# A change to a kernel

A Trainium2 kernel in raw Bass. Each change is traced through the code before it is run; then its result is given, and at the end why.

## The inputs

From the reference program:

~~~python
kernel_name = 'mk_early_fusion_d1_tok_img768_r4_a2e494'
~~~

The reference program's inputs, by name, type and shape:

~~~text
x: float32 [64, 1, 96, 96]
txt: float32 [64, 128, 192]
L0_tok_W: float32 [192, 256]
L0_attn_ln_g: float32 [192]
L0_attn_ln_b: float32 [192]
L0_attn_W_qkv: float32 [192, 576]
L0_attn_b_qkv: float32 [576]
L0_attn_qn_g: float32 [16]
L0_attn_qn_b: float32 [16]
L0_attn_kn_g: float32 [16]
L0_attn_kn_b: float32 [16]
L0_attn_W_proj: float32 [192, 192]
L0_attn_b_proj: float32 [192]
L0_ffn_gumbel_weights: float32 [3]
L0_ffn_n1l_g: float32 [192]
L0_ffn_n1l_b: float32 [192]
L0_ffn_n1s_g: float32 [192]
L0_ffn_n1s_b: float32 [192]
L0_ffn_w_qkv: float32 [192, 576]
L0_ffn_w_proj: float32 [192, 192]
L0_ffn_b_proj: float32 [192]
L0_ffn_n2l_g: float32 [192]
L0_ffn_n2l_b: float32 [192]
L0_ffn_n2s_g: float32 [192]
L0_ffn_n2s_b: float32 [192]
L0_ffn_w_fc1: float32 [192, 768]
L0_ffn_b_fc1: float32 [768]
L0_ffn_w_fc2: float32 [768, 192]
L0_ffn_b_fc2: float32 [192]
~~~

## The kernel

This version passes the check below. Parts that the changes do not touch are left out, as marked.

~~~python
from contextlib import ExitStack
import concourse.bass as bass
from concourse import mybir
F32 = mybir.dt.float32
F16 = mybir.dt.float16
ALU = mybir.AluOpType
ACT = mybir.ActivationFunctionType
AX_X = mybir.AxisListType.X
BATCH = 64
IMG = 36
TXT = 128
SEQ = IMG + TXT
D = 192
H = 12
HD = D // H
# ... lines 16 to 18 left out
PAIRS = BATCH // 2
LARGE = PAIRS // 2
KEEP = (D, D // 2, D // 3)
P = 128
C = 3
# ... lines 24 to 26 left out
LO = D - P
BLK = 64
NPT = H // 2
HG = 3
NHG = H // HG
TILES = C * NHG
WS = 64.0
# ... lines 34 to 38 left out
def at(n, per, k):
    if isinstance(n, int):
        return n * per + k
    j, off = n
    return j * (2 * per) + (off * per + k)
def later(n, k):
    return not isinstance(n, int) or n >= k
def build(nc, a):
    ctx = ExitStack()
    with ctx:
        def sb(name, shape, dt=F32):
            return ctx.enter_context(nc.sbuf_tensor(name, shape, dt))
        def sem(name):
            return ctx.enter_context(nc.semaphore(name))
        def sems(name):
            return [sem(f"{name}{i}") for i in range(2)]
        h1_dram = nc.dram_tensor("h1_scratch", [PAIRS, P, C * D], F32, kind="Internal").ap()
        x2_dram = nc.dram_tensor("x2_scratch", [PAIRS, P, C * D], F32, kind="Internal").ap()
        bank = [ctx.enter_context(nc.psum_tensor(f"bank{i}", [P, 512], F32)) for i in range(8)]
        SM = [bank[0], bank[1]]
# ... lines 59 to 64 stand in the diff
            return half(TP[b])[:, 0:NPT * SEQ].rearrange("p (t s) -> p t s", t=NPT)
        idf = sb("idf", [P, P])
        idh = sb("idh", [P, P], F16)
        ones = sb("ones", [P, P])
        neghalf = sb("neghalf", [P, 72])
        tokw = sb("tokw", [P, 2, D])
        w_qkv = {k: sb(f"w_qkv_{k}", [P, 4, 3 * D], F16) for k in ("A", "L", "S")}
        w_prj = {k: sb(f"w_prj_{k}", [P, 4, D], F16) for k in ("A", "L", "S")}
        w_fc1 = {k: sb(f"w_fc1_{k}", [P, 4, HID], F16) for k in ("L", "S")}
        w_fc2 = [sb(f"w_fc2_{i}", [P, NHT, k]) for i, k in enumerate((D,) + KEEP)]
        b_qkv = {k: sb(f"b_qkv_{k}", [P, 3 * D]) for k in ("A", "L", "S")}
        b_prj = {k: sb(f"b_prj_{k}", [P, D]) for k in ("A", "L", "S")}
# ... lines 77 to 83 left out
        hin = [sb(f"hin{i}", [P, C, D]) for i in range(2)]
# ... lines 85 to 89 left out
        xn = sb("xn", [P, C, D])
        xs = sb("xs", [P, C, 3 * P], F16)
        xt = sb("xt", [P, C, 3, P], F16)
        resx = [sb(f"resx{i}", [P, C, D]) for i in range(2)]
        resb = [sb(f"resb{i}", [P, C, D]) for i in range(2)]
        qk = sb("qk", [P, 2, C, D])
# ... lines 96 to 101 stand in the diff
        kT = sb("kT", [P, NPT, 2 * SEQ], F16)
        v1 = [sb(f"v1_{i}", [P, C, H, 32]) for i in range(2)]
        negmax = sb("negmax", [P, C, H])
        probs = sb("probs", [P, C, H, SEQ])
        oT = sb("oT", [P, 3, C, P])
        rden = sb("rden", [P, C, H])
        on = sb("on", [P, C, D])
        os_ = sb("os_", [P, C, 3 * P], F16)
        ou = sb("ou", [P, C, 3, P], F16)
# ... lines 111 to 132 left out
        s_tokin, s_hin = sems("tokens_loaded"), sems("h1_loaded")
        s_tokmm, s_toksb = sem("tok_multiplied"), sem("tok_copied")
        s_stats, s_aggr, s_ve, s_rstd = sem("stats"), sem("aggr"), sem("var_eps"), sem("rstd")
        s_xn, s_resx, s_resb = sem("xn_ready"), sem("resx_ready"), sem("resb_ready")
# ... lines 137 to 142 stand in the diff
        s_sc, s_mx = sem("scores_for_max"), sem("max_taken")
        s_mh, s_ml = sem("max_hi"), sem("max_lo")
        s_qmpe, s_qm = sem("shifted_q_transposed"), sem("shifted_qT_ready")
        s_st, s_ex = sem("scores_for_exp"), sem("exp_done")
        s_otpe, s_ot = sem("pv_multiplied"), sem("oT_copied")
        s_onpe, s_rden, s_on = sem("o_transposed"), sem("denominators"), sem("o_normed")
        s_ohi, s_olo, s_oupe, s_ou = sem("o_hi"), sem("o_lo"), sem("ou_transposed"), sem("ou_ready")
        s_ype, s_y = sem("proj_multiplied"), sem("attention_added")
        s_stored = sems("attention_stored")
        s_mx2, s_mh1 = sems("mlp_x2_loaded"), sems("mlp_h1_loaded")
        m_stats, m_aggr, m_ve, m_rstd = sem("m_stats"), sem("m_aggr"), sem("m_var_eps"), sem("m_rstd")
        m_xn, m_hi, m_lo, m_tpe, m_t = sem("m_xn"), sem("m_hi"), sem("m_lo"), sem("m_transposed"), sem("mT_ready")
        m_r1, m_res = sem("m_res_half"), sem("m_res")
# ... lines 156 to 182 stand in the diff
            base = 0 if k == "A" else PAIRS
            return n - base if isinstance(n, int) else n[0] * 2 + (n[1] - base)
        def run_mlp(eng, mstep):
# ... lines 186 to 195 left out
        def at_parity(n, per):
            return per * (n // 2 + 1) if isinstance(n, int) else n[0] * per + per * (n[1] // 2 + 1)
# ... lines 198 to 208 left out
        def _(sp):
# ... lines 210 to 233 left out
            for i, (g, b) in enumerate((("attn_qn_g", "attn_qn_b"), ("attn_kn_g", "attn_kn_b"))):
                load(tmpw[:, 1, 32 * i:32 * i + HD], a[g].partition_broadcast(P))
                load(tmpw[:, 1, 32 * i + HD:32 * i + 2 * HD], a[b].partition_broadcast(P))
            def index(p):
# ... lines 238 to 243 stand in the diff
                    sp.dma_start(hin[u][:, 0:2, :], txt).then_inc(s_tokin[u], 16)
# ... lines 245 to 268 stand in the diff
                p = index(m if isinstance(m, int) else m[0] * 2 + m[1])
                for dst, src, s in ((x2in, x2_dram, s_mx2), (h1in, h1_dram, s_mh1)):
                    sp.dma_start(dst[u][:, :, :].rearrange("p c d -> p (c d)"),
# ... lines 272 to 289 left out
        def _(pool):
# ... lines 291 to 308 left out
            pool.wait_ge(s_idm, 3)
            nc.gpsimd.memset(ks[:, :, 2 * HD:2 * HD + 2], 1.0)
            for t in v1:
# ... lines 312 to 346 stand in the diff
            def mres(m, u, k):
                for s in (s_mx2, s_mh1):
                    pool.wait_ge(s[u], at_parity(m, 16))
# ... lines 350 to 357 left out
            def mstep(m, u, kb, kf):
                if kf:
                    mfront(plus(m, 1), 1 - u)
                mres(m, u, kb)
            mfront(0, 0)
# ... lines 363 to 389 stand in the diff
                    act.wait_ge(s_qk, at(n, C, C))
                if later(n, 1):
                    act.wait_ge(s_ktpe, at(plus(n, -1), 2, 2))
                src = qk[:, 1, :, :].rearrange("p c (h d) -> p (c h) d", h=H).unsqueeze(2)
                nc.scalar.activation(ks[:, :, 0:2 * HD].rearrange("p g (r d) -> p g r d", r=2),
                                     src.to_broadcast([P, C * H, 2, HD]), ACT.Copy).then_inc(s_khi, 1)
                if later(n, 1):
                    act.wait_ge(s_qmpe, at(plus(n, -1), 2, 2))
                src = qk[:, 0, :, :].rearrange("p c (h d) -> p (c h) d", h=H).unsqueeze(2)
# ... lines 399 to 459 stand in the diff
                    act.wait_ge(m_tpe, at(plus(m, -1), 2, 2))
                nc.scalar.activation(xs[:, :, 0:D], xn[:, :, :], ACT.Copy).then_inc(m_hi, 1)
# ... lines 462 to 478 left out
        def _(dve):
# ... lines 480 to 554 left out
            def norm_stats(n, h, s_st, s_ag, s_v, lanes):
# ... lines 556 to 562 left out
                for lane, (mul, add) in enumerate(lanes):
                    V.tensor_scalar(ve[:, lane, :], mv[:, :, 1], mul, add, ALU.mult, ALU.add).then_inc(s_v, 1)
            def lows(n, src, dst, s_hi, s_lo):
                dve.wait_ge(s_hi, at(n, 1, 1))
                V.tensor_tensor(dst[:, :, D:2 * P], src[:, :, P:D], dst[:, :, P:D],
# ... lines 568 to 580 stand in the diff
                for c in range(C):
# ... lines 582 to 625 stand in the diff
                V.tensor_tensor(qk[:, :, :, :], qk[:, :, :, :],
                                gains[:, :, :].unsqueeze(2).to_broadcast([P, 2, C, D]),
                                ALU.mult).then_inc(s_qkg, 1)
                dve.wait_ge(s_qkg, at(n, 1, 1))
# ... lines 630 to 636 stand in the diff
                                ALU.subtract).then_inc(s_klo, 1)
                dve.wait_ge(s_qhi, at(n, 1, 1))
                V.scalar_tensor_tensor(out=qs[:, :, HD:2 * HD],
# ... lines 640 to 650 stand in the diff
                    rows = P if c < 2 else IMG_END
                    dve.wait_ge(s_sc, at(n, TILES, t + 1))
                    V.tensor_reduce(out=negmax[0:rows, c, heads_of(g)],
                                    in_=SM[t % 2][0:rows, 0:HG * SEQ].rearrange("p (h s) -> p h s", h=HG),
                                    op=ALU.max, axis=AX_X, negate=True).then_inc(s_mx, 1)
            def shift(n):
                dve.wait_ge(s_mx, at(n, TILES, TILES))
                nm = negmax[:, :, :].rearrange("p c h -> p (c h)")
# ... lines 659 to 727 stand in the diff
                dve.wait_ge(m_rstd, at(m, 1, 1))
                if later(m, 1):
# ... lines 730 to 759 left out
        def _(pe):
# ... lines 761 to 782 left out
            def split_product(out, lhs, w, cols):
                for i, (t, slot) in enumerate(((0, 0), (0, 1), (2, 0), (1, 2), (1, 3))):
                    last = mm(out, lhs[:, t, :], w[:, slot, cols], start=i == 0, stop=i == 4)
                return last
# ... lines 787 to 794 left out
            def transposes_heads(src, s_inc, before):
                for b in range(2):
                    before(b)
                    r = IMG_AT[b]
                    for t in range(NPT):
                        tr(half(TP[b])[:, t * SEQ:t * SEQ + TXT],
                           src[:, H * b + 2 * t:H * b + 2 * t + 2, :].rearrange("p a k -> p (a k)"), idh[:, :])
                    for t in range(NPT):
                        last = tr(half(TP[b])[:, t * SEQ + TXT:(t + 1) * SEQ],
# ... lines 804 to 862 stand in the diff
                        r = BLK * (h % 2)
                        cols = slice(i * SEQ, (i + 1) * SEQ)
                        for b in ((c,) if c < 2 else (0, 1)):
# ... lines 866 to 868 left out
                                m = IMG_END
                            q = 0 if c < 2 else IMG_AT[b]
# ... lines 871 to 958 stand in the diff
                def before(i):
                    if later(m, 1):
                        pe.wait_ge(m_t, at(plus(m, -1), 2, 2))
# ... lines 962 to 1042 left out
~~~

## The check

Each version is built for the chip and then run in the instruction-level simulator with its race detector on. The run must end, and the outputs must be finite and agree with the reference within bounds. A version can fail by a data race, a semaphore race, a deadlock, NaN or inf, wrong values, a read of memory that it has not written, or a refusal by the build. The simulator fills memory that was never written with NaN and refuses most reads of bytes that still belong to an earlier tile.

## Change 1, to the kernel above

~~~diff
--- before.py
+++ after.py
@@ -59,6 +59,10 @@
         SE = [bank[2], bank[3]]
         TP = [bank[4], bank[5]]
         G0, G1 = bank[6], bank[7]
+        QK_BANK = (G0, G1, G0)
+        V_BANK = ((G1, 0), (G1, D), (G0, 0))
+        O_BANK = (SE[0], SE[1], SE[0])
+        Y_BANK = ((SE[1], 0), (SE[1], D), (SE[0], 0))
         def half(b):
             return b[:, :].bitcast(F16)
         def item(b):
@@ -96,6 +100,7 @@
         sq = sb("sq", [P, 2, C, D])
         hvar = sb("hvar", [P, 72])
         hrstd = sb("hrstd", [P, 72])
+        newton = sb("newton", [P, 72])
         qs = sb("qs", [P, C * H, BLK], F16)
         ks = sb("ks", [P, C * H, BLK], F16)
         qT = sb("qT", [P, NPT, 2 * SEQ], F16)
@@ -137,6 +142,7 @@
         s_xhi, s_xlo, s_xtpe, s_xt = sem("x_hi"), sem("x_lo"), sem("x_transposed"), sem("xT_ready")
         s_qkmm, s_qk, s_vmm, s_v = sem("qk_multiplied"), sem("qk_copied"), sem("v_multiplied"), sem("v_copied")
         s_sq, s_hvar, s_hve, s_hrstd = sem("qk_squared"), sem("head_var"), sem("head_var_eps"), sem("head_rstd")
+        s_hln, s_newton = sem("head_log"), sem("head_rstd_refined")
         s_qkn, s_qkg, s_qkb = sem("qk_normed"), sem("qk_gained"), sem("qk_shifted")
         s_qhi, s_khi, s_qlo, s_klo, s_mz = sem("q_hi"), sem("k_hi"), sem("q_lo"), sem("k_lo"), sem("shift_cleared")
         s_ktpe, s_kt, s_qtpe, s_qt = sem("k_transposed"), sem("kT_ready"), sem("q_transposed"), sem("qT_ready")
@@ -156,27 +162,27 @@
         m_f1, m_g, m_f2, m_y = sem("fc1_multiplied"), sem("gelu_done"), sem("fc2_multiplied"), sem("mlp_added")
         s_out = sems("output_stored")
         block = ctx.enter_context(nc.Block())
+        UNITS = 2 * PAIRS
         def kind(n):
+            if not 0 <= n < UNITS:
+                return None
             return "A" if n < PAIRS else "L" if n < PAIRS + LARGE else "S"
-        def run_steps(eng, front, step):
-            front(0, 0, "A")
-            n = 0
-            last = 2 * PAIRS - 1
-            while n <= last:
+        def run_steps(eng, step):
+            n = -2
+            while n <= UNITS:
+                kinds = [kind(n + i) for i in (-1, 0, 1, 2)]
                 end = n
-                while end < last and kind(end + 1) == kind(n):
+                while [kind(end + i) for i in (-1, 0, 1, 2)] == kinds:
                     end += 1
-                for _ in range(2 if n == 0 else 0):
-                    step(n, n % 2, kind(n), kind(n + 1))
+                pairs = (end - n) // 2
+                if n < 2 or n % 2 or pairs < 2:
+                    step(n, n % 2, *kinds)
                     n += 1
-                pairs = (end - n) // 2
-                with eng.Fori(n // 2, n // 2 + pairs) as j:
-                    for u in range(2):
-                        step((j, u), u, kind(n), kind(n))
-                n += 2 * pairs
-                while n <= end:
-                    step(n, n % 2, kind(n), kind(n + 1) if n < last else None)
-                    n += 1
+                else:
+                    with eng.Fori(n // 2, n // 2 + pairs) as j:
+                        for u in range(2):
+                            step((j, u), u, *kinds)
+                    n += 2 * pairs
         def plus(n, k):
             return n + k if isinstance(n, int) else (n[0], n[1] + k)
         def pair_of(n, k):
@@ -238,6 +244,8 @@
                 return p if isinstance(p, int) else sp.snap(p)
             def load_unit(n, u, k):
                 p = index(pair_of(n, k))
+                if later(n, 2):
+                    sp.wait_ge(s_resb, at(plus(n, -2), 1, 1))
                 if k == "A":
                     txt = a["txt"].rearrange("(q b) t d -> q t b d", b=2)[bass.ds(p, 1), :, :, :]\
                         .rearrange("q t b d -> t (q b) d")
@@ -245,24 +253,21 @@
                     xp = a["patches"][bass.ds(p, 1), :, :, :].rearrange("o p t n -> p (o t) n")
                     sp.dma_start(patches[u][:, :, :], xp).then_inc(s_tokin[u], 16)
                 else:
-                    sp.wait_ge(s_stored[u], stored_count(n, u))
                     src = h1_dram[bass.ds(p, 1), :, :].rearrange("o p f -> p (o f)")
                     sp.dma_start(hin[u][:, :, :].rearrange("p c d -> p (c d)"), src).then_inc(s_hin[u], 16)
-            def stored_count(n, u):
-                return 16 * (n // 2 + 1 - PAIRS // 2) if isinstance(n, int) else \
-                    n[0] * 16 + 16 * (n[1] // 2 + 1 - PAIRS // 2)
-            def front(n, u, k):
-                load_unit(n, u, k)
-            def step(n, u, kb, kf):
-                if kf:
-                    load_unit(plus(n, 1), 1 - u, kf)
-                p = index(pair_of(n, kb))
-                sp.wait_ge(s_y, at(n, 3, 3))
-                dst = h1_dram if kb == "A" else x2_dram
+            def store_unit(n, u, k):
+                p = index(pair_of(n, k))
+                sp.wait_ge(s_y, at(n, C, C))
+                dst = h1_dram if k == "A" else x2_dram
                 sp.dma_start(dst[bass.ds(p, 1), :, :].rearrange("o p f -> p (o f)"),
                              outb[u][:, :, :].rearrange("p c d -> p (c d)")).then_inc(s_stored[u], 16)
+            def step(n, u, ko, kb, kf, kp):
+                if kp:
+                    load_unit(plus(n, 2), u, kp)
+                if ko:
+                    store_unit(plus(n, -1), 1 - u, ko)
             sp.wait_ge(s_zero, 1)
-            run_steps(sp, front, step)
+            run_steps(sp, step)
             for u in range(2):
                 sp.wait_ge(s_stored[u], 16 * PAIRS)
             def mload(m, u):
@@ -312,35 +317,36 @@
                 last = nc.gpsimd.memset(t[:, :, :, HD:HD + 1], 1.0)
             last.then_inc(s_zero, 1)
             pool.wait_ge(s_zero, 1)
-            def front(n, u, k):
+            def power(n):
                 pool.wait_ge(s_ve, at(n, 2, 2))
                 nc.gpsimd.tensor_tensor(rstd[:, :, :], ve[:, :, :],
                                         neghalf[:, 0:2 * C].rearrange("p (a c) -> p a c", a=2),
                                         ALU.pow).then_inc(s_rstd, 1)
+            def residual(n, u, k):
+                pool.wait_ge(s_xn, at(n, C, C))
                 if k == "A":
+                    pool.wait_ge(s_tokin[u], at_parity(n, 32))
                     pool.wait_ge(s_toksb, at(n, 1, 1))
-                    pool.wait_ge(s_tokin[u], at_parity(n, 32))
-                    base = hin[u]
                 else:
                     pool.wait_ge(s_resx, resx_count(n))
-                    base = resx[u]
                 if later(n, 2):
-                    pool.wait_ge(s_y, at(plus(n, -2), 3, 3))
-                nc.gpsimd.tensor_tensor(resb[u][:, :, :], base[:, :, :],
+                    pool.wait_ge(s_y, at(plus(n, -2), C, C))
+                nc.gpsimd.tensor_tensor(resb[u][:, :, :], (hin if k == "A" else resx)[u][:, :, :],
                                         b_prj[k][:, :].unsqueeze(1).to_broadcast([P, C, D]),
                                         ALU.add).then_inc(s_resb, 1)
-                if k == "A":
-                    pool.wait_ge(s_hve, at(n, 1, 1))
-                    nc.gpsimd.tensor_tensor(hrstd[:, :], hvar[:, :], neghalf[:, :], ALU.pow).then_inc(s_hrstd, 1)
+            def clear_shift(n):
                 if later(n, 1):
                     pool.wait_ge(s_qmpe, at(plus(n, -1), 2, 2))
                 zero = zeros[:, 0:1].unsqueeze(2).to_broadcast([P, C * H, 2])
                 nc.gpsimd.tensor_tensor(qs[:, :, 2 * HD:2 * HD + 2], zero, zero, ALU.add).then_inc(s_mz, 1)
-            def step(n, u, kb, kf):
-                if kf:
-                    front(plus(n, 1), 1 - u, kf)
+            def step(n, u, ko, kb, kf, kp):
+                if kf:
+                    residual(plus(n, 1), 1 - u, kf)
+                    clear_shift(plus(n, 1))
+                if kp:
+                    power(plus(n, 2))
             pool.wait_ge(s_wv, SETUP_STEPS)
-            run_steps(pool, front, step)
+            run_steps(pool, step)
             def mfront(m, u):
                 pool.wait_ge(m_ve, at(m, 1, 1))
                 nc.gpsimd.tensor_tensor(rstd[:, 0, :], ve[:, 0, :], neghalf[:, 0:C], ALU.pow).then_inc(m_rstd, 1)
@@ -363,27 +369,37 @@
             run_mlp(pool, mstep)
         @block.scalar
         def _(act):
-            def front_tok(n, u, k):
+            def tok_copy(n, u, k):
                 if k != "A":
                     return
                 act.wait_ge(s_tokmm, at(n, 1, 1))
                 if later(n, 2):
-                    act.wait_ge(s_y, at(plus(n, -2), 3, 3))
+                    act.wait_ge(s_xn, at(plus(n, -2), C, C))
+                    act.wait_ge(s_resb, at(plus(n, -2), 1, 1))
                 nc.scalar.activation(hin[u][0:IMG_END, 2, :], G1[0:IMG_END, 0:D], ACT.Copy).then_inc(s_toksb, 1)
-            def front_x(n, u, k):
+            def x_high(n):
                 act.wait_ge(s_xn, at(n, C, C))
                 if later(n, 1):
                     act.wait_ge(s_xtpe, at(plus(n, -1), 2, 2))
                 nc.scalar.activation(xs[:, :, 0:D], xn[:, :, :], ACT.Copy).then_inc(s_xhi, 1)
-                act.wait_ge(s_xtpe, at(n, 2, 2))
-                nc.scalar.activation(xt[:, 2, :, :].rearrange("p t n -> p (t n)"), half(TP[1])[:, 0:3 * P],
-                                     ACT.Copy).then_inc(s_xt, 1)
-            def front_sq(n, u, k):
+            def rows_copy(n, dst, s_pe, s_done, i):
+                c0, cn = ((0, 2), (2, 1))[i]
+                act.wait_ge(s_pe, at(n, 2, i + 1))
+                nc.scalar.activation(dst[:, c0:c0 + cn, :, :].rearrange("p c t n -> p (c t n)"),
+                                     half(TP[i])[:, 0:3 * cn * P], ACT.Copy).then_inc(s_done, 1)
+            def qk_square(n, k):
                 if k != "A":
                     return
                 act.wait_ge(s_qk, at(n, C, C))
                 nc.scalar.activation(sq[:, :, :, :], qk[:, :, :, :], ACT.Square).then_inc(s_sq, 1)
-            def front_hi(n, u, k):
+            def head_power(n, k):
+                if k != "A":
+                    return
+                act.wait_ge(s_hve, at(n, 1, 1))
+                nc.scalar.activation(hrstd[:, :], hvar[:, :], ACT.Ln).then_inc(s_hln, 1)
+                act.wait_ge(s_hln, at(n, 1, 1))
+                nc.scalar.activation(hrstd[:, :], hrstd[:, :], ACT.Exp, scale=-0.5).then_inc(s_hrstd, 1)
+            def qk_high(n, k):
                 if k == "A":
                     act.wait_ge(s_qkb, at(n, 1, 1))
                 else:
@@ -399,61 +415,65 @@
                 dst = qs[:, :, :].rearrange("p g (r d) -> p g r d", d=HD)[:, :, 0:4:3, :]
                 nc.scalar.activation(dst, src.to_broadcast([P, C * H, 2, HD]), ACT.Copy,
                                      scale=SCALE).then_inc(s_qhi, 1)
-            def front_t(n, u, k):
-                act.wait_ge(s_ktpe, at(n, 2, 2))
-                nc.scalar.activation(kT[:, :, SEQ:2 * SEQ], item(1), ACT.Copy).then_inc(s_kt, 1)
-                act.wait_ge(s_qtpe, at(n, 2, 2))
-                nc.scalar.activation(qT[:, :, SEQ:2 * SEQ], item(1), ACT.Copy).then_inc(s_qt, 1)
-            def exps(n):
-                act.wait_ge(s_qmpe, at(n, 2, 2))
-                nc.scalar.activation(qT[:, :, SEQ:2 * SEQ], item(1), ACT.Copy).then_inc(s_qm, 1)
-                for t in range(TILES):
+            def heads_copy(n, dst, s_pe, s_done):
+                act.wait_ge(s_pe, at(n, 2, 2))
+                nc.scalar.activation(dst[:, :, SEQ:2 * SEQ], item(1), ACT.Copy).then_inc(s_done, 1)
+            def exps(n, tiles):
+                for t in tiles:
                     c, g = divmod(t, NHG)
                     rows = P if c < 2 else IMG_END
                     act.wait_ge(s_st, at(n, TILES, t + 1))
-                    if t == 0:
-                        if later(n, 1):
-                            act.wait_ge(s_otpe, at(plus(n, -1), 2, 2))
+                    if t == 0 and later(n, 1):
+                        act.wait_ge(s_otpe, at(plus(n, -1), 2, 2))
                     nc.scalar.activation(probs[0:rows, c, heads_of(g), :],
                                          SE[t % 2][0:rows, 0:HG * SEQ].rearrange("p (h s) -> p h s", h=HG),
                                          ACT.Exp).then_inc(s_ex, 1)
-            def outs(n):
-                for b, bk in enumerate((G1, G0)):
+            def o_copy(n):
+                for b in range(2):
                     act.wait_ge(s_otpe, at(n, 2, b + 1))
-                    if b == 0:
-                        if later(n, 1):
-                            act.wait_ge(s_onpe, at(plus(n, -1), 3, 3))
-                    o = bk[:, 0:3 * SEQ].rearrange("p (g s) -> p g s", g=3)
+                    if b == 0 and later(n, 1):
+                        act.wait_ge(s_onpe, at(plus(n, -1), C, C))
+                    o = SM[b][:, 0:3 * SEQ].rearrange("p (g s) -> p g s", g=3)
                     nc.scalar.activation(oT[:, :, b, :], o[:, :, 0:TXT], ACT.Copy).then_inc(s_ot, 1)
                     nc.scalar.activation(oT[:, :, 2, IMG_AT[b]:IMG_AT[b] + IMG], o[:, :, TXT:SEQ],
                                          ACT.Copy).then_inc(s_ot, 1)
-                act.wait_ge(s_on, at(n, 3, 3))
+            def o_high(n):
+                act.wait_ge(s_on, at(n, C, C))
                 if later(n, 1):
                     act.wait_ge(s_oupe, at(plus(n, -1), 2, 2))
                 nc.scalar.activation(os_[:, :, 0:D], on[:, :, :], ACT.Copy).then_inc(s_ohi, 1)
-                act.wait_ge(s_oupe, at(n, 2, 2))
-                nc.scalar.activation(ou[:, 2, :, :].rearrange("p t n -> p (t n)"), half(TP[1])[:, 0:3 * P],
-                                     ACT.Copy).then_inc(s_ou, 1)
-            def front(n, u, k):
-                front_tok(n, u, k)
-                front_x(n, u, k)
-                front_sq(n, u, k)
-                front_hi(n, u, k)
-                front_t(n, u, k)
-            def step(n, u, kb, kf):
-                nx, v = plus(n, 1), 1 - u
-                if kf:
-                    front_tok(nx, v, kf)
-                    front_x(nx, v, kf)
-                    front_sq(nx, v, kf)
-                exps(n)
-                if kf:
-                    front_hi(nx, v, kf)
-                outs(n)
-                if kf:
-                    front_t(nx, v, kf)
+            def step(n, u, ko, kb, kf, kp):
+                prev, nx, n2 = plus(n, -1), plus(n, 1), plus(n, 2)
+                if kf:
+                    rows_copy(nx, xt, s_xtpe, s_xt, 0)
+                    rows_copy(nx, xt, s_xtpe, s_xt, 1)
+                if ko:
+                    o_high(prev)
+                    rows_copy(prev, ou, s_oupe, s_ou, 0)
+                    rows_copy(prev, ou, s_oupe, s_ou, 1)
+                if kf:
+                    qk_square(nx, kf)
+                if kb:
+                    heads_copy(n, qT, s_qmpe, s_qm)
+                    exps(n, range(0, 4))
+                if kf:
+                    head_power(nx, kf)
+                if kb:
+                    exps(n, range(4, TILES))
+                if kf:
+                    qk_high(nx, kf)
+                if kp:
+                    tok_copy(n2, u, kp)
+                if kb:
+                    o_copy(n)
+                if kf:
+                    heads_copy(nx, kT, s_ktpe, s_kt)
+                if kp:
+                    x_high(n2)
+                if kf:
+                    heads_copy(nx, qT, s_qtpe, s_qt)
             act.wait_ge(s_wv, SETUP_STEPS)
-            run_steps(act, front, step)
+            run_steps(act, step)
             def mfront(m, u):
                 act.wait_ge(m_xn, at(m, C, C))
                 if later(m, 1):
@@ -568,13 +588,14 @@
                                 ALU.subtract).then_inc(s_lo, 1)
                 V.tensor_tensor(dst[:, :, 2 * P:3 * P], src[:, :, 0:P], dst[:, :, 0:P],
                                 ALU.subtract).then_inc(s_lo, 1)
-            def front_x(n, u, k):
+            def x_stats(n, u, k):
                 if k == "A":
                     dve.wait_ge(s_tokin[u], at_parity(n, 32))
                     dve.wait_ge(s_toksb, at(n, 1, 1))
                 else:
                     dve.wait_ge(s_hin[u], hin_count(n))
                 norm_stats(n, hin[u], s_stats, s_aggr, s_ve, ((1.0 + EPS, EPS * EPS), (1.0, EPS)))
+            def x_norm(n, u, k):
                 dve.wait_ge(s_rstd, at(n, 1, 1))
                 if later(n, 1):
                     dve.wait_ge(s_xhi, at(plus(n, -1), 1, 1))
@@ -582,44 +603,51 @@
                     V.tensor_scalar(xn[:, c, :], hin[u][:, c, :], mv[:, c, 0:1], rstd[:, 0, c:c + 1],
                                     ALU.subtract, ALU.mult).then_inc(s_xn, 1)
                 if k != "A":
+                    dve.wait_ge(s_resb, at(plus(n, -2), 1, 1))
                     for c in range(C):
                         V.tensor_scalar(resx[u][:, c, :], hin[u][:, c, :], mv[:, c, 0:1], rstd[:, 1, c:c + 1],
                                         ALU.subtract, ALU.mult).then_inc(s_resx, 1)
                 dve.wait_ge(s_xn, at(n, C, C))
-                lows(n, xn, xs, s_xhi, s_xlo)
-                dve.wait_ge(s_xtpe, at(n, 2, 1))
-                V.tensor_copy(xt[:, 0:2, :, :].rearrange("p c t n -> p (c t n)"),
-                              half(TP[0])[:, 0:6 * P]).then_inc(s_xt, 1)
-            def front_qk(n, u, k, c):
+            def qk_copy(n, k, c):
                 dve.wait_ge(s_qkmm, at(n, C, c + 1))
-                if c == 0:
-                    if later(n, 1):
-                        dve.wait_ge(s_qhi, at(plus(n, -1), 1, 1))
+                if c == 0 and later(n, 1):
+                    dve.wait_ge(s_qhi, at(plus(n, -1), 1, 1))
                 V.scalar_tensor_tensor(out=qk[:, :, c, :],
-                                       in0=G0[:, 0:2 * D].rearrange("p (a d) -> p a d", a=2), scalar=1.0 / WS,
+                                       in0=QK_BANK[c][:, 0:2 * D].rearrange("p (a d) -> p a d", a=2),
+                                       scalar=1.0 / WS,
                                        in1=b_qkv[k][:, 0:2 * D].rearrange("p (a d) -> p a d", a=2),
                                        op0=ALU.mult, op1=ALU.add).then_inc(s_qk, 1)
-            def front_v(n, u, k):
-                for c in range(C):
+            def v_copy(n, u, k, chunks):
+                for c in chunks:
+                    bk, o = V_BANK[c]
                     dve.wait_ge(s_vmm, at(n, 2, 1 if c < 2 else 2))
-                    o = 0 if c != 1 else D
-                    if c == 0:
-                        if later(n, 2):
-                            dve.wait_ge(s_otpe, at(plus(n, -2), 2, 2))
+                    if c == 0 and later(n, 2):
+                        dve.wait_ge(s_otpe, at(plus(n, -2), 2, 2))
                     V.scalar_tensor_tensor(out=v1[u][:, c, :, 0:HD],
-                                           in0=G1[:, o:o + D].rearrange("p (h d) -> p h d", h=H), scalar=1.0 / WS,
+                                           in0=bk[:, o:o + D].rearrange("p (h d) -> p h d", h=H), scalar=1.0 / WS,
                                            in1=b_qkv[k][:, 2 * D:3 * D].rearrange("p (h d) -> p h d", h=H),
                                            op0=ALU.mult, op1=ALU.add).then_inc(s_v, 1)
-            def front_norm(n, u, k):
+            def head_variance(n, k):
                 if k != "A":
                     return
-                heads = qk[:, :, :, :].rearrange("p a c (h d) -> p (a c h) d", h=H)
                 dve.wait_ge(s_sq, at(n, 1, 1))
                 V.tensor_reduce(out=hvar[:, :], in_=sq[:, :, :, :].rearrange("p a c (h d) -> p (a c h) d", h=H),
                                 op=ALU.add, axis=AX_X).then_inc(s_hvar, 1)
                 dve.wait_ge(s_hvar, at(n, 1, 1))
                 V.tensor_scalar(hvar[:, :], hvar[:, :], 1.0 / HD, EPS, ALU.mult, ALU.add).then_inc(s_hve, 1)
+            def head_norm(n, k):
+                if k != "A":
+                    return
+                heads = qk[:, :, :, :].rearrange("p a c (h d) -> p (a c h) d", h=H)
                 dve.wait_ge(s_hrstd, at(n, 1, 1))
+                V.scalar_tensor_tensor(out=newton[:, :], in0=hrstd[:, :], scalar=-0.5, in1=hrstd[:, :],
+                                       op0=ALU.mult, op1=ALU.mult).then_inc(s_newton, 1)
+                dve.wait_ge(s_newton, at(n, 3, 1))
+                V.tensor_tensor(newton[:, :], newton[:, :], hvar[:, :], ALU.mult).then_inc(s_newton, 1)
+                dve.wait_ge(s_newton, at(n, 3, 2))
+                V.scalar_tensor_tensor(out=hrstd[:, :], in0=newton[:, :], scalar=1.5, in1=hrstd[:, :],
+                                       op0=ALU.add, op1=ALU.mult).then_inc(s_newton, 1)
+                dve.wait_ge(s_newton, at(n, 3, 3))
                 V.tensor_tensor(heads, heads, hrstd[:, :].unsqueeze(2).to_broadcast([P, 72, HD]),
                                 ALU.mult).then_inc(s_qkn, 1)
                 dve.wait_ge(s_qkn, at(n, 1, 1))
@@ -630,7 +658,7 @@
                 V.tensor_tensor(qk[:, :, :, :], qk[:, :, :, :],
                                 shifts[:, :, :].unsqueeze(2).to_broadcast([P, 2, C, D]),
                                 ALU.add).then_inc(s_qkb, 1)
-            def front_lo(n, u, k):
+            def qk_low(n):
                 dve.wait_ge(s_khi, at(n, 1, 1))
                 V.tensor_tensor(ks[:, :, 3 * HD:4 * HD],
                                 qk[:, 1, :, :].rearrange("p c (h d) -> p (c h) d", h=H), ks[:, :, 0:HD],
@@ -640,11 +668,9 @@
                                        in0=qk[:, 0, :, :].rearrange("p c (h d) -> p (c h) d", h=H),
                                        scalar=SCALE, in1=qs[:, :, 0:HD], op0=ALU.mult,
                                        op1=ALU.subtract).then_inc(s_qlo, 1)
-            def front_t(n, u, k):
-                dve.wait_ge(s_ktpe, at(n, 2, 1))
-                V.tensor_copy(kT[:, :, 0:SEQ], item(0)).then_inc(s_kt, 1)
-                dve.wait_ge(s_qtpe, at(n, 2, 1))
-                V.tensor_copy(qT[:, :, 0:SEQ], item(0)).then_inc(s_qt, 1)
+            def heads_copy(n, dst, s_pe, s_done):
+                dve.wait_ge(s_pe, at(n, 2, 1))
+                V.tensor_copy(dst[:, :, 0:SEQ], item(0)).then_inc(s_done, 1)
             def maxes(n, tiles):
                 for t in tiles:
                     c, g = divmod(t, NHG)
@@ -659,69 +685,79 @@
                 V.tensor_copy(qs[:, :, 2 * HD], nm).then_inc(s_mh, 1)
                 dve.wait_ge(s_mh, at(n, 1, 1))
                 V.tensor_tensor(qs[:, :, 2 * HD + 1], nm, qs[:, :, 2 * HD], ALU.subtract).then_inc(s_ml, 1)
-                dve.wait_ge(s_qmpe, at(n, 2, 1))
-                V.tensor_copy(qT[:, :, 0:SEQ], item(0)).then_inc(s_qm, 1)
-            def outs(n, u):
-                for c in range(C):
-                    bk = (G1, G0)[c % 2]
-                    o = bk[:, 0:3 * P].rearrange("p (h e) -> p h e", h=H)
-                    dve.wait_ge(s_onpe, at(n, C, c + 1))
-                    V.reciprocal(rden[:, c, :], o[:, :, HD]).then_inc(s_rden, 1)
-                    dve.wait_ge(s_rden, at(n, C, c + 1))
-                    if c == 0:
-                        if later(n, 1):
-                            dve.wait_ge(s_ohi, at(plus(n, -1), 1, 1))
-                    V.tensor_tensor(on[:, c, :].rearrange("p (h d) -> p h d", h=H), o[:, :, 0:HD],
-                                    rden[:, c, :].unsqueeze(2).to_broadcast([P, H, HD]),
-                                    ALU.mult).then_inc(s_on, 1)
-                dve.wait_ge(s_on, at(n, C, C))
-                lows(n, on, os_, s_ohi, s_olo)
-                dve.wait_ge(s_oupe, at(n, 2, 1))
-                V.tensor_copy(ou[:, 0:2, :, :].rearrange("p c t n -> p (c t n)"),
-                              half(TP[0])[:, 0:6 * P]).then_inc(s_ou, 1)
+            def o_norm(n, c):
+                o = O_BANK[c][:, 0:3 * P].rearrange("p (h e) -> p h e", h=H)
+                dve.wait_ge(s_onpe, at(n, C, c + 1))
+                V.reciprocal(rden[:, c, :], o[:, :, HD]).then_inc(s_rden, 1)
+                dve.wait_ge(s_rden, at(n, C, c + 1))
+                if c == 0 and later(n, 1):
+                    dve.wait_ge(s_ohi, at(plus(n, -1), 1, 1))
+                V.tensor_tensor(on[:, c, :].rearrange("p (h d) -> p h d", h=H), o[:, :, 0:HD],
+                                rden[:, c, :].unsqueeze(2).to_broadcast([P, H, HD]),
+                                ALU.mult).then_inc(s_on, 1)
             def adds(n, u):
                 dve.wait_ge(s_resb, at(n, 1, 1))
                 if later(n, 2):
                     dve.wait_ge(s_stored[u], at_parity(plus(n, -2), 16))
                 for c in range(C):
-                    bk, o = ((G0, 0), (G0, D), (G1, 0))[c]
+                    bk, o = Y_BANK[c]
                     dve.wait_ge(s_ype, at(n, 2, 1 if c < 2 else 2))
                     V.scalar_tensor_tensor(out=outb[u][:, c, :], in0=bk[:, o:o + D], scalar=1.0 / WS,
                                            in1=resb[u][:, c, :], op0=ALU.mult, op1=ALU.add).then_inc(s_y, 1)
-            def front(n, u, k):
-                front_x(n, u, k)
-                for c in range(C):
-                    front_qk(n, u, k, c)
-                front_v(n, u, k)
-                front_norm(n, u, k)
-                front_lo(n, u, k)
-                front_t(n, u, k)
-            def step(n, u, kb, kf):
-                nx, v = plus(n, 1), 1 - u
-                maxes(n, range(0, 2))
-                if kf:
-                    front_x(nx, v, kf)
-                maxes(n, range(2, 6))
-                if kf:
-                    front_qk(nx, v, kf, 0)
-                maxes(n, range(6, 8))
-                if kf:
-                    front_qk(nx, v, kf, 1)
-                maxes(n, range(8, 10))
-                if kf:
-                    front_qk(nx, v, kf, 2)
-                maxes(n, range(10, 12))
-                shift(n)
-                if kf:
-                    front_v(nx, v, kf)
-                    front_norm(nx, v, kf)
-                    front_lo(nx, v, kf)
-                outs(n, u)
-                adds(n, u)
-                if kf:
-                    front_t(nx, v, kf)
+            def step(n, u, ko, kb, kf, kp):
+                prev, nx, n2, v = plus(n, -1), plus(n, 1), plus(n, 2), 1 - u
+                if kb:
+                    maxes(n, (0, 1))
+                if ko:
+                    o_norm(prev, 0)
+                    o_norm(prev, 1)
+                if kb:
+                    maxes(n, (2, 3))
+                if ko:
+                    o_norm(prev, 2)
+                if kf:
+                    qk_copy(nx, kf, 0)
+                if kb:
+                    maxes(n, (4, 5))
+                if ko:
+                    dve.wait_ge(s_on, at(prev, C, C))
+                    lows(prev, on, os_, s_ohi, s_olo)
+                if kf:
+                    qk_copy(nx, kf, 1)
+                if kb:
+                    maxes(n, (6, 7))
+                if kf:
+                    qk_copy(nx, kf, 2)
+                if kb:
+                    maxes(n, (8, 9))
+                if ko:
+                    adds(prev, v)
+                if kf:
+                    v_copy(nx, v, kf, (0, 1))
+                if kb:
+                    maxes(n, (10, 11))
+                    shift(n)
+                if kf:
+                    v_copy(nx, v, kf, (2,))
+                if kb:
+                    heads_copy(n, qT, s_qmpe, s_qm)
+                if kf:
+                    head_variance(nx, kf)
+                    head_norm(nx, kf)
+                if kp:
+                    x_stats(n2, u, kp)
+                if kf:
+                    qk_low(nx)
+                if kp:
+                    x_norm(n2, u, kp)
+                if kf:
+                    heads_copy(nx, kT, s_ktpe, s_kt)
+                if kp:
+                    lows(n2, xn, xs, s_xhi, s_xlo)
+                if kf:
+                    heads_copy(nx, qT, s_qtpe, s_qt)
             dve.wait_ge(s_zero, 1)
-            run_steps(dve, front, step)
+            run_steps(dve, step)
             def mfront(m, u):
                 dve.wait_ge(s_mx2[u], at_parity(m, 16))
                 norm_stats(m, x2in[u], m_stats, m_aggr, m_ve, ((1.0, EPS),))
@@ -804,59 +840,57 @@
                                   src[r:r + IMG, 2 * H + 2 * t:2 * H + 2 * t + 2, :]
                                   .rearrange("p a k -> p (a k)"), idh[r:r + IMG, r:r + IMG])
                     last.then_inc(s_inc, 1)
-            def front_tok(n, u, k):
+            def tok(n, u, k):
                 if k != "A":
                     return
                 pe.wait_ge(s_tokin[u], at_parity(n, 32))
-                if later(n, 2):
-                    pe.wait_ge(s_y, at(plus(n, -2), 3, 3))
                 if later(n, 1):
-                    pe.wait_ge(s_v, at(plus(n, -1), 3, 3))
+                    pe.wait_ge(s_v, at(plus(n, -1), C, 2))
                 for t in range(2):
                     last = mm(G1[0:IMG_END, 0:D], patches[u][:, t, :], tokw[:, t, :], start=t == 0, stop=t == 1)
                 last.then_inc(s_tokmm, 1)
-            def front_x(n, u, k):
+            def x_transposes(n):
                 pe.wait_ge(s_xlo, at(n, 2, 2))
                 def before(i):
                     if later(n, 1):
                         pe.wait_ge(s_qt, at(plus(n, -1), 2, 2))
                 transposes_rows(xs, s_xtpe, before)
-            def front_qk(n, u, k, c):
-                pe.wait_ge(s_xt, at(n, 2, 2))
+            def qk_product(n, k, c):
                 if c == 0:
-                    if later(n, 2):
-                        pe.wait_ge(s_y, at(plus(n, -2), 3, 2))
-                if later(n, 1) or c:
-                    pe.wait_ge(s_qk, at(n, C, c))
-                split_product(G0[:, 0:2 * D], xt[:, c, :, :], w_qkv[k], slice(0, 2 * D)).then_inc(s_qkmm, 1)
-            def front_v(n, u, k):
-                if k == "A":
+                    pe.wait_ge(s_xt, at(n, 2, 2))
+                    if later(n, 1):
+                        pe.wait_ge(s_v, at(plus(n, -1), C, C))
+                elif c == 1 and k == "A":
                     pe.wait_ge(s_toksb, at(n, 1, 1))
-                if later(n, 2):
-                    pe.wait_ge(s_y, at(plus(n, -2), 3, 3))
-                for c in range(C):
-                    if c == 2:
-                        pe.wait_ge(s_v, at(n, C, 2))
-                    o = 0 if c != 1 else D
-                    last = split_product(G1[:, o:o + D], xt[:, c, :, :], w_qkv[k], slice(2 * D, 3 * D))
-                    if c:
-                        last.then_inc(s_vmm, 1)
-            def front_t(n, u, k):
+                elif c == 2:
+                    pe.wait_ge(s_qk, at(n, C, 1))
+                split_product(QK_BANK[c][:, 0:2 * D], xt[:, c, :, :], w_qkv[k],
+                              slice(0, 2 * D)).then_inc(s_qkmm, 1)
+            def v_product(n, k, chunks):
+                pe.wait_ge(s_qk, at(n, C, 2 if chunks[0] == 0 else 3))
+                for c in chunks:
+                    bk, o = V_BANK[c]
+                    last = split_product(bk[:, o:o + D], xt[:, c, :, :], w_qkv[k], slice(2 * D, 3 * D))
+                last.then_inc(s_vmm, 1)
+            def k_transposes(n):
                 pe.wait_ge(s_klo, at(n, 1, 1))
-                def before_k(i):
+                def before(b):
                     if later(n, 1):
-                        pe.wait_ge(s_ou, at(plus(n, -1), 2, 2))
-                transposes_heads(ks, s_ktpe, before_k)
+                        pe.wait_ge(s_qm, at(plus(n, -1), 2, 2))
+                    else:
+                        pe.wait_ge(s_xt, at(n, 2, 2))
+                transposes_heads(ks, s_ktpe, before)
+            def q_transposes(n):
                 pe.wait_ge(s_qlo, at(n, 1, 1))
                 pe.wait_ge(s_mz, at(n, 1, 1))
-                def before_q(i):
+                def before(b):
                     pe.wait_ge(s_kt, at(n, 2, 2))
-                transposes_heads(qs, s_qtpe, before_q)
+                transposes_heads(qs, s_qtpe, before)
             def scores(n, tiles, bank_of, keys_out, s_free, s_done):
                 lhs, rhs = (kT, qT) if keys_out else (qT, kT)
                 for t in tiles:
                     c, g = divmod(t, NHG)
-                    if later(n, 1) or t >= 2:
+                    if t >= 2:
                         pe.wait_ge(s_free, at(n, TILES, t - 1))
                     for i in range(HG):
                         h = heads_of(g).start + 2 * i
@@ -871,88 +905,111 @@
                             last = mm(bank_of[t % 2][q:q + m, cols], lhs[r:r + BLK, h // 2, o:o + m],
                                       rhs[r:r + BLK, h // 2, SEQ * b:SEQ * (b + 1)], start=True, stop=True)
                     last.then_inc(s_done, 1)
-            def shift(n, kf):
+            def max_scores(n, tiles):
+                if tiles[0] == 0:
+                    pe.wait_ge(s_kt, at(n, 2, 2))
+                    pe.wait_ge(s_qt, at(n, 2, 2))
+                    if later(n, 1):
+                        pe.wait_ge(s_ot, at(plus(n, -1), 4, 4))
+                scores(n, tiles, SM, False, s_mx, s_sc)
+            def exp_scores(n):
+                if later(n, 1):
+                    pe.wait_ge(s_y, at(plus(n, -1), C, C))
+                pe.wait_ge(s_qm, at(n, 2, 2))
+                scores(n, range(TILES), SE, True, s_ex, s_st)
+            def shift(n, ko, kf):
                 pe.wait_ge(s_ml, at(n, 1, 1))
                 def before(b):
-                    if kf:
+                    if ko:
+                        pe.wait_ge(s_ou, at(plus(n, -1), 2, 2))
+                    else:
                         pe.wait_ge(s_xt, at(plus(n, 1), 2, 2))
                 transposes_heads(qs, s_qmpe, before)
-                pe.wait_ge(s_qm, at(n, 2, 2))
-            def pv(n, u, kf):
+            def pv(n, u):
                 pe.wait_ge(s_ex, at(n, TILES, TILES))
-                for b, bk in enumerate((G1, G0)):
-                    if kf and b == 0:
-                        pe.wait_ge(s_v, at(plus(n, 1), C, C))
-                    elif kf:
-                        pe.wait_ge(s_qk, at(plus(n, 1), C, C))
+                pe.wait_ge(s_v, at(n, C, C))
+                for b in range(2):
                     for g in range(3):
                         o = slice(g * SEQ, (g + 1) * SEQ)
                         for h in range(4 * g, 4 * g + 4):
                             q = 32 * (h % 4)
-                            mm(bk[q:q + 32, o], v1[u][:, b, h, :], probs[:, b, h, :], start=True, stop=False,
+                            mm(SM[b][q:q + 32, o], v1[u][:, b, h, :], probs[:, b, h, :], start=True, stop=False,
                                tile_position=(0, q))
                         r = IMG_AT[b]
                         for h in range(4 * g, 4 * g + 4):
                             q = 32 * (h % 4)
-                            last = mm(bk[q:q + 32, o], v1[u][r:r + IMG, 2, h, :], probs[r:r + IMG, 2, h, :],
+                            last = mm(SM[b][q:q + 32, o], v1[u][r:r + IMG, 2, h, :], probs[r:r + IMG, 2, h, :],
                                       start=False, stop=True, tile_position=(r, q))
                     last.then_inc(s_otpe, 1)
-            def outs(n, k):
-                for c in range(C):
-                    bk = (G1, G0)[c % 2]
+            def o_transposes(n, c):
+                if c == 0:
                     pe.wait_ge(s_ot, at(n, 4, 4))
-                    if c == 2:
-                        pe.wait_ge(s_on, at(n, C, 1))
-                    for g in range(3):
-                        last = tr(bk[:, g * P:(g + 1) * P], oT[:, g, c, :], idf[:, :])
-                    last.then_inc(s_onpe, 1)
+                elif c == 2:
+                    pe.wait_ge(s_on, at(n, C, 1))
+                for g in range(3):
+                    last = tr(O_BANK[c][:, g * P:(g + 1) * P], oT[:, g, c, :], idf[:, :])
+                last.then_inc(s_onpe, 1)
+            def ou_transposes(n, kf):
                 pe.wait_ge(s_olo, at(n, 2, 2))
                 def before(i):
-                    pe.wait_ge(s_qm, at(n, 2, 2))
+                    if kf:
+                        pe.wait_ge(s_xt, at(plus(n, 2), 2, 2))
                 transposes_rows(os_, s_oupe, before)
+            def proj(n, k):
                 pe.wait_ge(s_ou, at(n, 2, 2))
+                pe.wait_ge(s_on, at(n, C, C))
                 for c in range(C):
-                    bk, o = ((G0, 0), (G0, D), (G1, 0))[c]
-                    if c == 0 or c == 2:
-                        pe.wait_ge(s_on, at(n, C, 3))
+                    bk, o = Y_BANK[c]
                     last = split_product(bk[:, o:o + D], ou[:, c, :, :], w_prj[k], slice(0, D))
                     if c:
                         last.then_inc(s_ype, 1)
-            def front(n, u, k):
-                front_tok(n, u, k)
-                front_x(n, u, k)
-                for c in range(C):
-                    front_qk(n, u, k, c)
-                front_v(n, u, k)
-                front_t(n, u, k)
-            def step(n, u, kb, kf):
-                nx, v = plus(n, 1), 1 - u
-                pe.wait_ge(s_kt, at(n, 2, 2))
-                pe.wait_ge(s_qt, at(n, 2, 2))
-                scores(n, range(0, 4), SM, False, s_mx, s_sc)
-                if kf:
-                    front_tok(nx, v, kf)
-                    front_x(nx, v, kf)
-                scores(n, range(4, 8), SM, False, s_mx, s_sc)
-                if kf:
-                    front_qk(nx, v, kf, 0)
-                scores(n, range(8, 10), SM, False, s_mx, s_sc)
-                if kf:
-                    front_qk(nx, v, kf, 1)
-                scores(n, range(10, 12), SM, False, s_mx, s_sc)
-                if kf:
-                    front_qk(nx, v, kf, 2)
-                shift(n, kf)
-                scores(n, range(0, 6), SE, True, s_ex, s_st)
-                if kf:
-                    front_v(nx, v, kf)
-                scores(n, range(6, 12), SE, True, s_ex, s_st)
-                pv(n, u, kf)
-                outs(n, kb)
-                if kf:
-                    front_t(nx, v, kf)
+            def step(n, u, ko, kb, kf, kp):
+                prev, nx, n2 = plus(n, -1), plus(n, 1), plus(n, 2)
+                if kf:
+                    x_transposes(nx)
+                if kb:
+                    max_scores(n, (0, 1))
+                if ko:
+                    o_transposes(prev, 0)
+                    o_transposes(prev, 1)
+                if kb:
+                    max_scores(n, (2, 3))
+                if kf:
+                    qk_product(nx, kf, 0)
+                if ko:
+                    o_transposes(prev, 2)
+                if kb:
+                    max_scores(n, (4, 5))
+                if kf:
+                    qk_product(nx, kf, 1)
+                if kb:
+                    max_scores(n, (6, 7))
+                if ko:
+                    ou_transposes(prev, kf)
+                if kf:
+                    qk_product(nx, kf, 2)
+                if kb:
+                    max_scores(n, (8, 9))
+                if ko:
+                    proj(prev, ko)
+                if kf:
+                    v_product(nx, kf, (0, 1))
+                if kb:
+                    max_scores(n, (10, 11))
+                if kf:
+                    v_product(nx, kf, (2,))
+                if kb:
+                    shift(n, ko, kf)
+                    exp_scores(n)
+                if kp:
+                    tok(n2, u, kp)
+                if kb:
+                    pv(n, u)
+                if kf:
+                    k_transposes(nx)
+                    q_transposes(nx)
             pe.wait_ge(s_zero, 1)
-            run_steps(pe, front, step)
+            run_steps(pe, step)
             yacc = (bank[3], G0, G1)
             def mT_transposes(m):
                 pe.wait_ge(m_lo, at(m, 2, 2))
~~~

### Trace

1. Hunks in order, without judgement.
- Bank tables: QK in G0/G1/G0, V in G1/G1/G0, O in SE0/SE1/SE0, Y in SE1/SE1/SE0.
- New `newton` [P,72] fp32 (288 bytes), new semaphores `s_hln` and `s_newton`.
- `run_steps` runs n from -2 to 64 with kinds of n-1, n, n+1, n+2.
- SP: loads two units ahead behind `s_resb`; the `s_stored` wait on the h1 read goes; stores one unit late.
- Pool: `power`, `residual` and `clear_shift` are separate; the head pow is gone.
- ACT: row copies of both TP banks, Ln/Exp, P·V output read from SM.
- DVE: Newton refinement, new order, new banks.
- PE: new order and new waits.

2. Does the driver cover each unit once? n=-2 has kinds (None,None,None,A), -1 (None,None,A,A), 0 (None,A,A,A). n=1 is emitted alone. At n=2 `end` stops at 30, so 14 pairs, j=1..14, cover 2..29. Then 30, 31, 32, 33 run singly; 34..45 in 6 pairs; 46..49 singly; 50..61 in 6 pairs; 62, 63, 64 singly. Each unit 0..63 is met once as kp, kf, kb and ko. Python gives -1 % 2 = 1, so parity holds. `at((j,-1),3,3)` = 6j, correct for unit 2j-1. `at_parity` with offset -3 gives 16(j-1), correct for unit 2j-3.

3. Does the h1 read lose its order with the store? Load 32 waits `s_resb` ≥ 31. Pool's residual(30) waited for `s_y` of unit 28, and adds(28) waited for `s_stored[0]` at unit 26. Parity stores are serial, so store 0 has landed. Load 63 goes through resb(61), y(59), stored[1] for 57, past unit 31. The wait was redundant.

4. hin and patches reuse. Load n+2 waits `s_resb` of n. Residual waited for three `s_xn`, plus `s_toksb` (hence PE's patch reads) for A, or `s_resx` for L/S, the last hin reader. ACT's hin write also waits on `s_xn` and `s_resb` of n-2. resx is rewritten only after `s_resb` of n-2. These are ordered by counts, not by queue position.

5. G0 and G1. qk(0) waits for three `s_v` of the previous unit. qk(1) in G1 waits for `s_toksb` for A. qk(2) in G0 waits for `s_qk` ≥ 1 of its unit. V(0,1) waits for two `s_qk`, V(2) for three. tok(n+2) in G1 waits for `s_v` count 2 of unit n+1, and chunks 0 and 1 are exactly G1's. DVE may still read chunk 2, in G0. No two engines meet in a bank.

6. SE. o_transposes(prev,0/1) follow pv(prev), which waited for all 12 `s_ex`. Chunk 2 reuses SE0 after `s_on` ≥ 1, which follows both the reciprocal and the multiply of chunk 0. proj waits for three `s_on`. exp_scores tiles 0 and 1 lost their `s_free` wait; is SE free? `pe.wait_ge(s_y, at(plus(n, -1), C, C))` closes it. proj's two products in SE1 run one after the other in disjoint columns, so clearing bits harms no open group.

7. SM. Max tile 0 waits for `s_ot` 4 of the previous unit; tiles from 2 wait for `s_mx`. pv writes SM after `s_ml`, which follows `s_mx` 12. pv b=1 writes SM1 while ACT reads SM0.

8. TP sequence in a middle step: x(n+1) waits `s_qt(n)`; ou(n-1) waits `s_xt` at `plus(n, 2)`, where the local n is prev, hence unit n+1; shift(n) waits `s_ou(n-1)`; k(n+1) waits `s_qm(n)`; q(n+1) waits `s_kt(n+1)`. Edges: k(0) and shift(0) wait on `s_xt` of units 0 and 1. In step 63, ou(62) has no wait of its own, but max_scores(63) waited `s_qt` 2. In step 64, ou(63) follows `s_qm(63)` in exp_scores.

9. SBUF copies. xt is overwritten after `s_xtpe` of the new unit, behind the old v_product on PE; the Trainium skill's TensorE page says matmuls complete in program order. ou is covered likewise by `s_oupe`, kT by `s_ktpe`. xn waits `s_xhi` of the previous unit, qk waits `s_qhi`, qs waits `s_qmpe`, v1 waits `s_otpe` of n-2, oT waits `s_onpe`, resb waits `s_y` of n-2.

10. Pool's rstd overwrite: power(n+2) waits `s_ve(n+2)`, which DVE gives after x_norm(n+1), resx included. The skill's PSUM page calls the Vector queue strict FIFO.

11. Head rstd. hvar = mean square + EPS is positive, so Ln is finite. Exp(-0.5 Ln v) gives r. Newton forms -0.5r², times v, then (+1.5)·r, which is r(1.5-0.5vr²), correct. Waits stand at 3n+1, 3n+2, 3n+3; `s_hln` stands between Ln and the in-place Exp. Only units 0..31 increment, contiguous. ACT rewrites hrstd after the next `s_hve`, behind DVE's last reader. The skill's ScalarE page warns about table error; one Newton pass shrinks it quadratically. Operands are fp32 SBUF, legal.

12. Cycles, middle step n. ACT copies xt(n+1), then needs `s_on(prev)` 3. PE gives O 0/1, max 2/3, qk0, O2; DVE consumes maxes 0/1, norms, maxes 2/3, O2 in matching order. lows(prev) waits for ACT o_high, which is already unblocked. ou leads to proj, adds, then shift. ACT exps 0..3 need `s_qm`, and DVE makes its half before head_variance. head_power then needs `s_hve`, whose inputs `s_sq` and `s_hvar` do not need later exps. PE idles on `s_ex` meanwhile, and ACT resumes.

13. The tail: x_stats(n+2) needs tok_copy, which needs tok, after the twelve exp tiles. power(n+2) sits behind residual(n+1) (needs y(n-1), already added) and clear_shift(n+1) (needs `s_qmpe(n)`). k transposes need `s_klo`, before x_norm in DVE. lows(n+2) needs x_high, after ACT's kT copy, whose `s_ktpe` is due. No cycle.

14. First and last trips: step -2 runs tok(0), tok_copy, x_stats, power, x_norm, x_high, lows. Step -1 does residual(0), QKV(0), transposes. Step 64 finishes unit 63, and SP then waits 512 on both `s_stored`, matching 32 stores a parity. The MLP loads follow that wait, so yacc's bank[3] has been read.

15. Mixed increments: `s_xt` and `s_ou` are now both from ACT; `s_kt`, `s_qt`, `s_qm` are waited at the full 2, with the next unit gated behind. The two token loads share a semaphore but are waited at 32. Setup banks, the SBUF total and `resx_count` stand in left-out lines; growth is 288 bytes.

16. Weighing: no fault is found. The riskiest new accesses are the h1 read without its direct wait, closed by the `s_stored` wait in `adds` through `s_y` and `s_resb`, and exp scores over Y banks, closed by the `s_y` wait in `exp_scores`. The forecast is that the version should pass, the residual risk being unseen space.

Verdict before the run: it passes the check (chance of passing: 87 in 100).

### Result

The version passed the check.

## Why change 1 passed

A near version failed with a semaphore race:

~~~text
SemaphoreRace: PE (I-5838) waits for semaphore $143 kT_ready >= 1, which can be met by DVE (I-3027) (incremented it to 1) and also by Activation (I-937) (incremented it to 2): on hardware the wait may pass after either.
~~~

From that version to this one:

~~~diff
--- before.py
+++ after.py
@@ -246,5 +246,4 @@
                 p = index(pair_of(n, k))
                 if later(n, 2):
-                    sp.wait_ge(s_xn, at(plus(n, -2), C, C))
                     sp.wait_ge(s_resb, at(plus(n, -2), 1, 1))
                 if k == "A":
@@ -255,10 +254,6 @@
                     sp.dma_start(patches[u][:, :, :], xp).then_inc(s_tokin[u], 16)
                 else:
-                    sp.wait_ge(s_stored[u], stored_count(n))
                     src = h1_dram[bass.ds(p, 1), :, :].rearrange("o p f -> p (o f)")
                     sp.dma_start(hin[u][:, :, :].rearrange("p c d -> p (c d)"), src).then_inc(s_hin[u], 16)
-            def stored_count(n):
-                return 16 * (n // 2 + 1 - PAIRS // 2) if isinstance(n, int) else \
-                    n[0] * 16 + 16 * (n[1] // 2 + 1 - PAIRS // 2)
             def store_unit(n, u, k):
                 p = index(pair_of(n, k))
@@ -329,4 +324,5 @@
                                         ALU.pow).then_inc(s_rstd, 1)
             def residual(n, u, k):
+                pool.wait_ge(s_xn, at(n, C, C))
                 if k == "A":
                     pool.wait_ge(s_tokin[u], at_parity(n, 32))
@@ -889,5 +885,5 @@
                 pe.wait_ge(s_mz, at(n, 1, 1))
                 def before(b):
-                    pe.wait_ge(s_kt, at(n, 2, b + 1))
+                    pe.wait_ge(s_kt, at(n, 2, 2))
                 transposes_heads(qs, s_qtpe, before)
             def scores(n, tiles, bank_of, keys_out, s_free, s_done):
~~~

The place that the message points to is the reuse of the two TP banks between the K and Q transposes; the other lines that differ add, move or drop waits on `s_xn` and `s_stored` and do not touch `s_kt`. After `k_transposes`, bank TP[0] is drained by DVE (`V.tensor_copy(dst[:, :, 0:SEQ], item(0))`) and TP[1] by ACT (`dst[:, :, SEQ:2 * SEQ]`). Both copies add 1 to the same `s_kt`, and no printed line orders one before the other.

In this version `before(b)` in `q_transposes` waits `pe.wait_ge(s_kt, at(n, 2, 2))` for both values of b. For unit 0 that is 2, reached only when both copies are done.

The near version waited `at(n, 2, b + 1)`, which is 1 for b = 0. The message says that kT_ready >= 1 can be met by DVE (I-3027) or by Activation (I-937). If ACT finished first, PE could overwrite TP[0] while DVE still reads it. That outcome was not run.

The deciding rule comes from the message: a wait must not be satisfiable by either of two unordered increments. The other waits on `s_kt`, `s_qt` and `s_qm` also ask for 2 per unit. `s_xt` and `s_ou` now come from ACT alone. The pass settles nothing about the chip.

The trace in hindsight. The forecast was right. Step 15 decided it: "`s_kt`, `s_qt`, `s_qm` are waited at the full 2", and step 8 placed the q(n+1) wait on `s_kt(n+1)`. Step 12 lists PE's qk0 before O2 but leaves out that DVE takes `o_norm(prev, 2)` before `qk_copy(nx, kf, 0)`; neither product waits on the other's copy, so the conclusion stands. The setup banks, the SBUF total and `resx_count` rested on left-out lines; the pass settles them for the build and the simulator. The closing step named the h1 read and the SE banks as riskiest, not the shared semaphore.

To carry over. When two engines each drain one bank and add to one semaphore, and neither increment is ordered after the other or after the wait, check that every wait that frees either bank asks for the count of both copies, since a partial count does not say which engine finished.
